# A change to a kernel

A Trainium2 kernel in Tile. Each change is traced through the code before it is run; then its result is given, and at the end why.

## The kernel

This version passes the check below.

~~~python
from contextlib import ExitStack
import concourse.bass as bass
import concourse.tile as tile
from concourse import mybir
from concourse.masks import make_identity, make_upper_triangular
from concourse._compat import with_exitstack
F32 = mybir.dt.float32
I32 = mybir.dt.int32
U32 = mybir.dt.uint32
AF = mybir.ActivationFunctionType
ALU = mybir.AluOpType
AX = mybir.AxisListType
PSUM = bass.MemoryType.PSUM
DRAM = bass.MemoryType.DRAM
P = 128
LN_EPS = 1e-5
NORM_EPS = 1e-6
@with_exitstack
def linear_attention_then_moe(
    ctx: ExitStack,
    tc: tile.TileContext,
    x: bass.AP,
    wqT: bass.AP,
    bq: bass.AP,
    wkT: bass.AP,
    bk: bass.AP,
    wvT: bass.AP,
    bv: bass.AP,
    woT: bass.AP,
    wgT: bass.AP,
    wgu: bass.AP,
    w2r: bass.AP,
    out: bass.AP,
):
    nc = tc.nc
    NT, HID = x.shape
    B = 2
    S = NT // B
    H = wqT.shape[1] // P
    KVW = wkT.shape[1]
    KVH = KVW // P
    GR = H // KVH
    C = HID // P
    E = wgT.shape[1]
    K = 8
    F2 = wgu.shape[1] // C
    F = F2 // 2
    FC = w2r.shape[1] // HID
    FR = F - P
    NR = 3
    NTILE = NT // P
    TB = 512
    NS = TB // P
    NBLK = S // TB
    CAP = NT
    BS = P
    LB = CAP // BS
    SNAP = 6
    N1 = 48
    assert N1 <= (SNAP * TB * K - E * (BS - 1)) // BS and N1 % 2 == 0
    NB = (NT * K + E * (BS - 1)) // BS
    NP1 = N1 // 2
    NP2 = (NB - N1 + 1) // 2
    GP2 = 60
    assert NP2 % GP2 == 0 and 2 * GP2 <= P
    dram = ctx.enter_context(tc.tile_pool(name="dram", bufs=1, space=DRAM))
    x1_d = dram.tile([NT, HID], F32, name="x1_d")
    xn_d = dram.tile([NT + P, HID], F32, name="xn_d")
    acc_d = [dram.tile([NT + P, HID], F32, name=f"acc_d{s}") for s in range(2)]
    nr_d = dram.tile([B * NBLK, KVH, GR * TB], F32, name="nr_d")
    list_d = dram.tile([E * CAP + BS, 2], F32, name="list_d")
    const = ctx.enter_context(tc.tile_pool(name="const", bufs=1))
    ident = const.tile([P, P], F32, name="ident")
    make_identity(nc, ident)
    tri = const.tile([P, P], F32, name="tri")
    make_upper_triangular(nc, tri, 1.0, diag=False)
    ones = const.tile([P, P], F32, name="ones")
    nc.vector.memset(ones, 1.0)
    eps_t = const.tile([P, 1], F32, name="eps_t")
    nc.vector.memset(eps_t, LN_EPS)
    def iota(name, shape, pattern, cm):
        with tc.tile_pool(name="tmp_" + name, bufs=1) as tmp:
            ti = tmp.tile(shape, I32, name=name + "_i")
            nc.gpsimd.iota(ti, pattern, base=0, channel_multiplier=cm)
            tf = const.tile(shape, F32, name=name)
            nc.vector.tensor_copy(tf, ti)
        return tf
    tok = iota("tok", [P, NTILE], [[P, NTILE]], 1)
    eidx = iota("eidx", [P, E], [[1, E]], 0)
    ebase = iota("ebase", [P, E], [[CAP, E]], 0)
    pidx = iota("pidx", [P, 1], [[0, 1]], 1)
    gcol = iota("gcol", [P, NP2 // GP2], [[GP2, NP2 // GP2]], 0)
    thr = iota("thr", [P, LB], [[BS, LB]], 0)
    route = ctx.enter_context(tc.tile_pool(name="route", bufs=1))
    rio = ctx.enter_context(tc.tile_pool(name="rio", bufs=2))
    rn = ctx.enter_context(tc.tile_pool(name="rn", bufs=3))
    x1p = ctx.enter_context(tc.tile_pool(name="x1p", bufs=NS + 1))
    sm = ctx.enter_context(tc.tile_pool(name="sm", bufs=3))
    cy = ctx.enter_context(tc.tile_pool(name="cy", bufs=2))
    ps_r = ctx.enter_context(tc.tile_pool(name="ps_r", bufs=1, space=PSUM))
    wg_sb = route.tile([P, C, E], F32, name="wg_sb")
    cnt1 = route.tile([P, E], F32, name="cnt1")
    def transpose_rows(psum, dst, src):
        pt = psum.tile([P, C, P], F32, tag="pt", name="pt")
        for c in range(C):
            nc.tensor.transpose(pt[:, c, :], src[:, c * P : (c + 1) * P], ident)
        nc.vector.tensor_copy(dst, pt)
    def ln_stats(pool, src):
        st = pool.tile([P, 6], F32, tag="st", name="st")
        nc.vector.bn_stats(st, src)
        mv = pool.tile([P, 2], F32, tag="mv", name="mv")
        nc.vector.bn_aggr(mv, st)
        rs = pool.tile([P, 1], F32, tag="rs", name="rs")
        nc.scalar.activation(rs, mv[:, 1:2], AF.Sqrt, bias=eps_t)
        nc.vector.reciprocal(rs, rs)
        return mv, rs
    carry = [None]
    def route_tile(i, xn):
        xnT = rn.tile([P, C, P], F32, tag="rn", name="xnT")
        transpose_rows(ps_r, xnT, xn)
        pl = ps_r.tile([P, E], F32, tag="pt", name="pl")
        for c in range(C):
            nc.tensor.matmul(pl, xnT[:, c, :], wg_sb[:, c, :], start=(c == 0), stop=(c == C - 1))
        nmx = sm.tile([P, 1], F32, tag="nmx", name="nmx")
        nc.vector.tensor_reduce(nmx, pl, AX.X, ALU.max, negate=True)
        sc = sm.tile([P, E], F32, tag="sc", name="sc")
        ssum = sm.tile([P, 1], F32, tag="ssum", name="ssum")
        nc.scalar.activation(sc, pl, AF.Exp, bias=nmx, accum_out=ssum)
        nc.vector.reciprocal(ssum, ssum)
        nc.vector.tensor_scalar_mul(sc, sc, ssum)
        top = sm.tile([P, K], F32, tag="top", name="top")
        nc.vector.max(top, sc)
        ti = sm.tile([P, K], U32, tag="ti", name="ti")
        nc.vector.max_index(ti, top, sc)
        e8 = sm.tile([P, K], F32, tag="e8", name="e8")
        nc.vector.tensor_copy(e8, ti)
        mk = sm.tile([P, E], F32, tag="mk", name="mk")
        nc.vector.match_replace(mk, top, sc, -1.0)
        nc.vector.tensor_single_scalar(mk, mk, 0.0, ALU.is_lt)
        pr = ps_r.tile([P, 2, E], F32, tag="pt", name="pr")
        nc.tensor.matmul(pr[:, 0, :], tri, mk, start=True, stop=True)
        nc.tensor.matmul(pr[:, 1, :], ones, mk, start=True, stop=True)
        tsum = sm.tile([P, 1], F32, tag="tsum", name="tsum")
        nc.vector.tensor_reduce(tsum, top, AX.X, ALU.add)
        nc.vector.reciprocal(tsum, tsum)
        tw = sm.tile([P, K, 2], F32, tag="tw", name="tw")
        nc.vector.tensor_copy(tw[:, :, 0], tok[:, i : i + 1].to_broadcast([P, K]))
        nc.vector.tensor_scalar_mul(tw[:, :, 1], top, tsum)
        before = ebase if carry[0] is None else carry[0]
        pos = sm.tile([P, E], F32, tag="pos", name="pos")
        nc.vector.tensor_add(pos, before, pr[:, 0, :])
        after = cy.tile([P, E], F32, tag="carry", name="after")
        nc.vector.tensor_add(after, before, pr[:, 1, :])
        carry[0] = after
        oh = sm.tile([P, K, E], F32, tag="oh", name="oh", bufs=2)
        nc.vector.tensor_tensor(
            oh,
            eidx.unsqueeze(1).to_broadcast([P, K, E]),
            e8.unsqueeze(2).to_broadcast([P, K, E]),
            ALU.is_equal,
        )
        nc.vector.tensor_mul(oh, oh, pos.unsqueeze(1).to_broadcast([P, K, E]))
        pos8 = sm.tile([P, K], F32, tag="pos8", name="pos8")
        nc.vector.tensor_reduce(pos8, oh, AX.X, ALU.add)
        pi = sm.tile([P, K], I32, tag="pi", name="pi")
        nc.vector.tensor_copy(pi, pos8)
        for k in range(K):
            nc.gpsimd.indirect_dma_start(
                out=list_d[:, :],
                out_offset=bass.IndirectOffsetOnAxis(ap=pi[:, k : k + 1], axis=0),
                in_=tw[:, k, :],
                in_offset=None,
            )
    def finish_tile(i, x1):
        rows = slice(i * P, (i + 1) * P)
        xr = rio.tile([P, HID], F32, tag="xr", name="xr")
        nc.sync.dma_start(xr, x[rows, :])
        nc.vector.tensor_add(x1, x1, xr)
        nc.sync.dma_start(x1_d[rows, :], x1)
        mv, rs = ln_stats(sm, x1)
        xn = rn.tile([P, HID], F32, tag="rn", name="xn")
        nc.vector.tensor_scalar(xn, x1, mv[:, 0:1], rs, ALU.subtract, ALU.mult)
        nc.sync.dma_start(xn_d[rows, :], xn)
        route_tile(i, xn)
    waiting = []
    def finish_next():
        if waiting:
            finish_tile(*waiting.pop(0))
    def blocks_of(pool, name, counts, shift):
        ge = rn.tile([P, E, LB // 2], F32, tag="rn", name="ge")
        nb = pool.tile([P, E, 2], F32, name=name + "_2")
        src = pool.tile([P, E], F32, name=name + "_c")
        nc.vector.tensor_scalar_add(src, counts, -float(shift))
        for o in range(2):
            ls = slice(o * LB // 2, (o + 1) * LB // 2)
            nc.vector.tensor_tensor(
                ge,
                src.unsqueeze(2).to_broadcast([P, E, LB // 2]),
                thr[:, ls].unsqueeze(1).to_broadcast([P, E, LB // 2]),
                ALU.is_gt,
            )
            nc.vector.tensor_reduce(nb[:, :, o], ge, AX.X, ALU.add)
        n = pool.tile([P, E], F32, name=name)
        nc.vector.tensor_add(n, nb[:, :, 0], nb[:, :, 1])
        return n
    def running_sum(pool, name, v):
        o = pool.tile([P, E], F32, name=name)
        nc.vector.tensor_tensor_scan(o, ones[:, :E], v, 0.0, ALU.mult, ALU.add)
        return o
    def plan_round(pool, nblk, offs, npair, gp, fixed, later=()):
        ng = npair // gp
        n2 = 2 * gp
        t = lambda name, w=ng: pool.tile([P, w], F32, name=name)
        incl = running_sum(pool, "incl", nblk)
        total = incl[:, E - 1 : E]
        half = t("half", 1)
        if fixed:
            assert fixed % 2 == 0
            nc.vector.memset(half, fixed / 2.0)
        else:
            evens = t("evens", npair)
            ev_i = rn.tile([P, npair], I32, tag="rn", name="ev_i")
            nc.gpsimd.iota(ev_i, [[2, npair]], base=0, channel_multiplier=0)
            nc.vector.tensor_copy(evens, ev_i)
            nc.vector.tensor_tensor(evens, evens, total.to_broadcast([P, npair]), ALU.is_lt)
            nc.vector.tensor_reduce(half, evens, AX.X, ALU.add)
        sec = t("sec", 1)
        nc.vector.tensor_single_scalar(sec, pidx, float(gp), ALU.is_ge)
        pin = t("pin", 1)
        nc.vector.scalar_tensor_tensor(pin, sec, -float(gp), pidx, ALU.mult, ALU.add)
        pair = t("pair")
        nc.vector.tensor_scalar(pair, gcol[:, :ng], pin, None, ALU.add)
        first = t("first", 1)
        nc.vector.tensor_mul(first, sec, half)
        blk = t("blk")
        nc.vector.tensor_scalar(blk, pair, first, None, ALU.add)
        def expert_of(name, b):
            le = pool.tile([P, ng, E], F32, name="le_" + name)
            nc.vector.tensor_tensor(
                le,
                incl.unsqueeze(1).to_broadcast([P, ng, E]),
                b.unsqueeze(2).to_broadcast([P, ng, E]),
                ALU.is_le,
            )
            ex = t("ex_" + name)
            nc.vector.tensor_reduce(ex, le, AX.X, ALU.add)
            nc.vector.tensor_scalar_min(ex, ex, float(E - 1))
            return le, ex
        le, ej = expert_of("j", blk)
        nc.vector.tensor_mul(le, le, nblk.unsqueeze(1).to_broadcast([P, ng, E]))
        lj = t("lj")
        nc.vector.tensor_reduce(lj, le, AX.X, ALU.add)
        nc.vector.tensor_sub(lj, blk, lj)
        if offs is not None:
            nc.vector.tensor_tensor(
                le,
                eidx.unsqueeze(1).to_broadcast([P, ng, E]),
                ej.unsqueeze(2).to_broadcast([P, ng, E]),
                ALU.is_equal,
            )
            nc.vector.tensor_mul(le, le, offs.unsqueeze(1).to_broadcast([P, ng, E]))
            oj = t("oj")
            nc.vector.tensor_reduce(oj, le, AX.X, ALU.add)
            nc.vector.tensor_add(lj, lj, oj)
        nc.vector.tensor_scalar_min(lj, lj, float(LB - 1))
        row = t("row")
        nc.vector.scalar_tensor_tensor(row, ej, float(LB), lj, ALU.mult, ALU.add)
        if not fixed:
            end = t("end", 1)
            nc.vector.tensor_sub(end, total, half)
            nc.vector.tensor_mul(end, end, sec)
            nc.vector.tensor_add(end, end, half)
            valid = t("valid")
            nc.vector.tensor_scalar(valid, blk, end, None, ALU.is_lt)
            nc.vector.tensor_scalar_add(row, row, -float(E * LB))
            nc.vector.tensor_mul(row, row, valid)
            nc.vector.tensor_scalar_add(row, row, float(E * LB))
        row_i = pool.tile([P, ng], I32, name="row_i")
        nc.vector.tensor_copy(row_i, row)
        blk2 = t("blk2")
        nc.vector.tensor_scalar_add(blk2, blk, -float(NR))
        _, e2 = expert_of("2", blk2)
        keep = t("keep")
        nc.vector.tensor_tensor(keep, ej, e2, ALU.is_equal)
        old = t("old")
        nc.vector.tensor_single_scalar(old, pair, float(NR), ALU.is_ge)
        nc.vector.tensor_mul(keep, keep, old)
        ew = t("ew")
        nc.vector.scalar_tensor_tensor(ew, keep, float(E), ej, ALU.mult, ALU.add)
        tid = pool.tile([P, ng, n2], I32, name="tid")
        wt = pool.tile([P, ng, n2], F32, name="wt")
        load = pool.tile([1, ng, n2], I32, name="load")
        lists = list_d.rearrange("(r f) o -> r (f o)", f=BS)
        order = ExitStack()
        for ins in later:
            order.enter_context(tc.issue_after(ins.ins))
        for g in range(ng):
            bl = rn.tile([P, BS, 2], F32, tag="rn", name="bl")
            nc.gpsimd.indirect_dma_start(
                out=bl[:n2].rearrange("p f o -> p (f o)"),
                out_offset=None,
                in_=lists,
                in_offset=bass.IndirectOffsetOnAxis(ap=row_i[:n2, g : g + 1], axis=0),
            )
            bt = rn.tile([P, 3, BS], F32, tag="rn", name="bt")
            nc.vector.tensor_copy(bt[:n2, :2, :], bl[:n2].rearrange("p f o -> p o f"))
            nc.vector.tensor_copy(bt[:n2, 2, :], ew[:n2, g : g + 1].to_broadcast([n2, P]))
            pt = ps_r.tile([P, 3, P], F32, tag="pt", name="pid")
            for o in range(3):
                nc.tensor.transpose(pt[:, o, :n2], bt[:n2, o, :], ident[:n2, :n2])
            nc.vector.tensor_copy(tid[:, g, :], pt[:, 0, :n2])
            nc.vector.tensor_copy(wt[:, g, :], pt[:, 1, :n2])
            nc.vector.tensor_copy(load[:, g, :], pt[:1, 2, :n2])
        order.close()
        return tid, wt, load
    with ExitStack() as actx:
        wts = actx.enter_context(tc.tile_pool(name="wts", bufs=1))
        xlp = actx.enter_context(tc.tile_pool(name="xlp", bufs=NBLK))
        mp = actx.enter_context(tc.tile_pool(name="mp", bufs=H))
        kva = actx.enter_context(tc.tile_pool(name="kva", bufs=1))
        sqp = actx.enter_context(tc.tile_pool(name="sqp", bufs=2 * GR + 2))
        nbp = actx.enter_context(tc.tile_pool(name="nbp", bufs=4))
        io = actx.enter_context(tc.tile_pool(name="io", bufs=5))
        lnp = actx.enter_context(tc.tile_pool(name="lnp", bufs=C))
        wk2 = actx.enter_context(tc.tile_pool(name="wk2", bufs=2))
        ps_acc = actx.enter_context(tc.tile_pool(name="ps_acc", bufs=NS, space=PSUM))
        ps_mm = actx.enter_context(tc.tile_pool(name="ps_mm", bufs=2, space=PSUM))
        ps_t = actx.enter_context(tc.tile_pool(name="ps_t", bufs=1, space=PSUM))
        wk_sb = wts.tile([P, C, KVW], F32, name="wk_sb")
        wv_sb = wts.tile([P, C, KVW], F32, name="wv_sb")
        wq_sb = wts.tile([P, C, H * P], F32, name="wq_sb")
        bk_sb = wts.tile([P, KVW], F32, name="bk_sb")
        bv_sb = wts.tile([P, KVH], F32, name="bv_sb")
        bq1_sb = wts.tile([P, H], F32, name="bq1_sb")
        nbq_sb = wts.tile([P, H], F32, name="nbq_sb")
        def load_key_weights():
            for c in range(C):
                nc.scalar.dma_start(wk_sb[:, c, :], wkT[c * P : (c + 1) * P, :])
            nc.scalar.dma_start(bk_sb, bk.to_broadcast([P, KVW]))
        def clear_lists():
            empty = lnp.tile([P, BS, 2], F32, tag="ln", name="empty")
            nc.vector.memset(empty, 0.0)
            slot = lnp.tile([P, BS], I32, tag="ln", name="slot")
            nc.gpsimd.iota(slot, [[1, BS]], base=NT, channel_multiplier=0)
            nc.vector.tensor_copy(empty[:, :, 0], slot)
            nz = E * CAP // (P * BS)
            nc.sync.dma_start(
                list_d[: E * CAP, :].rearrange("(p n f) o -> p n (f o)", p=P, n=nz),
                empty.rearrange("p f o -> p (f o)").unsqueeze(1).to_broadcast([P, nz, 2 * BS]),
            )
            nc.sync.dma_start(
                list_d[E * CAP :, :].rearrange("(p f) o -> p (f o)", p=1),
                empty[:1].rearrange("p f o -> p (f o)"),
            )
        def clear_accumulators(t):
            zero = x1p.tile([P, HID], F32, tag="x1", name="zero")
            nc.vector.memset(zero, 0.0)
            if t == 0:
                nc.sync.dma_start(xn_d[NT:, :], zero)
            n0, n1 = (NTILE + 1) * t // NBLK, (NTILE + 1) * (t + 1) // NBLK
            for d in acc_d:
                nc.sync.dma_start(
                    d[n0 * P : n1 * P, :].rearrange("(n p) f -> p n f", p=P),
                    zero.unsqueeze(1).to_broadcast([P, n1 - n0, HID]),
                )
        def load_other_weights(t):
            if t == 0:
                nc.scalar.dma_start(wv_sb, wvT.rearrange("(c p) n -> p c n", p=P))
                with nc.allow_non_contiguous_dma(reason="bias of the values, a column a head"):
                    nc.scalar.dma_start(bv_sb, bv.rearrange("o (g e) -> e (o g)", e=P))
            nc.scalar.dma_start(wq_sb[:, t, :], wqT[t * P : (t + 1) * P, :])
            if t == NBLK - 1:
                nc.scalar.dma_start(bq1_sb, bq)
                nc.vector.tensor_scalar_mul(nbq_sb, bq1_sb, -1.0)
                nc.vector.tensor_scalar_add(bq1_sb, bq1_sb, 1.0)
                nc.scalar.dma_start(wg_sb, wgT.rearrange("(c p) n -> p c n", p=P))
        assert C == NBLK
        def kv_block(b, t, gt, sks):
            r0 = b * S + t * TB
            xlT = xlp.tile([P, C, TB], F32, tag="xlT", name="xlT")
            for s in range(NS):
                xb = io.tile([P, HID], F32, tag="io", name="xb")
                ld = nc.sync.dma_start(xb, x[r0 + s * P : r0 + (s + 1) * P, :])
                mv, rs = ln_stats(sm, xb)
                xl = lnp.tile([P, HID], F32, tag="ln", name="xl")
                nc.vector.tensor_scalar(xl, xb, mv[:, 0:1], rs, ALU.subtract, ALU.mult)
                transpose_rows(ps_t, xlT[:, :, s * P : (s + 1) * P], xl)
                pk = ps_mm.tile([P, KVW], F32, tag="mm", name="pk")
                for c in range(C):
                    nc.tensor.matmul(pk, xlT[:, c, s * P : (s + 1) * P], wk_sb[:, c, :],
                                     start=(c == 0), stop=(c == C - 1))
                kt = wk2.tile([P, KVW], F32, tag="tmp", name="kt")
                nc.vector.tensor_add(kt, pk, bk_sb)
                ke = wk2.tile([P, KVW], F32, tag="qe", name="ke")
                nc.scalar.activation(ke, kt, AF.Relu, scale=-1.0)
                ex = nc.scalar.activation(ke, ke, AF.Exp, scale=-1.0)
                sk = wk2.tile([P, KVW], F32, tag="sk", name="sk")
                nc.vector.scalar_tensor_tensor(sk, kt, 0.0, ke, ALU.max, ALU.add)
                begin, end = t == 0 and s == 0, t == NBLK - 1 and s == NS - 1
                for c in range(C):
                    nc.tensor.matmul(gt[c], xl[:, c * P : (c + 1) * P], sk, start=begin, stop=end)
                if begin:
                    nc.gpsimd.tensor_copy(sks, sk)
                else:
                    nc.gpsimd.tensor_add(sks, sks, sk)
            return xlT, ld.ins, ex.ins
        def finish_kv(gt, sks):
            acc = kva.tile([P, KVH, 2, P], F32, tag="acc", name="kvacc")
            gs_sb = []
            for c in range(C):
                gc = lnp.tile([P, KVW], F32, tag="ln", name="gc")
                if c % 2:
                    nc.vector.tensor_copy(gc, gt[c])
                else:
                    nc.scalar.copy(gc, gt[c])
                gs_sb.append(gc)
            pr = ps_mm.tile([P, KVW], F32, tag="mm", name="pr")
            nc.tensor.matmul(pr, ones, sks, start=True, stop=True)
            ksr = wk2.tile([P, KVW], F32, tag="tmp", name="ksr")
            nc.scalar.copy(ksr, pr)
            pc = ps_mm.tile([P, KVH, P], F32, tag="mm", name="pc")
            for g in range(KVH):
                nc.tensor.matmul(pc[:, g, :], sks[:, g * P : (g + 1) * P], ones, start=True, stop=True)
            nc.vector.tensor_copy(acc[:, :, 1, :], pc)
            for g in range(KVH):
                gs = slice(g * P, (g + 1) * P)
                pg = ps_mm.tile([P, P], F32, tag="mm", name="pg")
                for c in range(C):
                    nc.tensor.matmul(pg, wv_sb[:, c, gs], gs_sb[c][:, gs],
                                     start=(c == 0), stop=(c == C - 1))
                nc.vector.scalar_tensor_tensor(acc[:, g, 0, :], ksr[:, gs], bv_sb[:, g : g + 1], pg,
                                               ALU.mult, ALU.add)
            return acc
        def fold_wo(acc):
            ms = []
            for h in range(H):
                wo = io.tile([P, HID], F32, tag="io", name="wo")
                nc.sync.dma_start(wo, woT[h * P : (h + 1) * P, :])
                pm = ps_mm.tile([P, HID], F32, tag="mm", name="pm")
                nc.tensor.matmul(pm, acc[:, h // GR, 0, :], wo, start=True, stop=True)
                m = mp.tile([P, HID], F32, tag="m", name="m")
                nc.scalar.copy(m, pm)
                ms.append(m)
            return ms
        def attn_block(b, t, xlT, ksum, ms):
            pa = [ps_acc.tile([P, HID], F32, tag="acc", name=f"acc{s}") for s in range(NS)]
            sq, sqn = {}, {}
            def stage_q(h):
                pq = ps_mm.tile([P, TB], F32, tag="mm", name="pq")
                for c in range(C):
                    nc.tensor.matmul(pq, wq_sb[:, c, h * P : (h + 1) * P], xlT[:, c, :],
                                     start=(c == 0), stop=(c == C - 1))
                qe = wk2.tile([P, TB], F32, tag="qe", name="qe")
                nc.scalar.activation(qe, pq, AF.Relu, bias=nbq_sb[:, h : h + 1], scale=-1.0)
                nc.scalar.activation(qe, qe, AF.Exp, scale=-1.0)
                sq[h] = sqp.tile([P, TB], F32, tag="sq", name="sq")
                nc.vector.scalar_tensor_tensor(sq[h], pq, bq1_sb[:, h : h + 1], qe, ALU.add, ALU.max)
            def stage_n(g):
                pn = ps_mm.tile([P, TB], F32, tag="mm", name="pn")
                w = P // GR
                for j in range(GR):
                    nc.tensor.matmul(pn[j * w : (j + 1) * w, :], ksum[:, g, 1, :w], sq[g * GR + j],
                                     start=True, stop=True)
                nr = wk2.tile([P, TB], F32, tag="tmp", name="nr")
                nc.vector.tensor_scalar_add(nr, pn, NORM_EPS)
                nc.vector.reciprocal(nr, nr)
                rows = nr_d[b * NBLK + t, g : g + 1, :]
                nc.sync.dma_start(rows.rearrange("o (j f) -> (o j) f", j=GR), nr[::w, :])
                for j in range(GR):
                    nb = nbp.tile([P, TB], F32, tag="nb", name="nb")
                    nc.sync.dma_start(nb, rows[:, j * TB : (j + 1) * TB].to_broadcast([P, TB]))
                    h = g * GR + j
                    sqn[h] = sq.pop(h)
                    nc.vector.tensor_mul(sqn[h], sqn[h], nb)
            def stage_o(h):
                a = sqn.pop(h)
                for s in range(NS):
                    nc.tensor.matmul(pa[s], a[:, s * P : (s + 1) * P], ms[h],
                                     start=(h == 0), stop=(h == H - 1))
            for h in range(H + 2 * GR):
                if h < H:
                    stage_q(h)
                if h < H and h % GR == GR - 1:
                    stage_n(h // GR)
                if h >= 2 * GR:
                    stage_o(h - 2 * GR)
                if h % GR == GR - 1:
                    finish_next()
            for s in range(NS):
                mv, rs = ln_stats(sm, pa[s])
                x1 = x1p.tile([P, HID], F32, tag="x1", name="x1")
                nc.vector.tensor_scalar(x1, pa[s], mv[:, 0:1], rs, ALU.subtract, ALU.mult)
                waiting.append(((b * S + t * TB) // P + s, x1))
        def key_state():
            gt = [ps_acc.tile([P, KVW], F32, tag="acc", name=f"gt{c}") for c in range(C)]
            return gt, kva.tile([P, KVW], F32, tag="sks", name="sks")
        load_key_weights()
        keys = key_state()
        xls = []
        for t in range(NBLK):
            xlT, ld, ex = kv_block(0, t, *keys)
            xls.append(xlT)
            with tc.issue_after(ld), tc.issue_after(ex):
                if t == 0:
                    clear_lists()
                clear_accumulators(t)
                load_other_weights(t)
        for b in range(B):
            acc = finish_kv(*keys)
            ms = fold_wo(acc)
            for t in range(NBLK):
                attn_block(b, t, xls[t], acc, ms)
                if b * NBLK + t == SNAP:
                    nc.vector.tensor_sub(cnt1, carry[0], ebase)
                    full = blocks_of(route, "full", cnt1, BS - 1)
                    upto = running_sum(route, "upto", full)
                    f1 = route.tile([P, E], F32, name="f1")
                    nc.vector.tensor_sub(f1, full, upto)
                    nc.vector.tensor_scalar(f1, f1, float(N1), 0.0, ALU.add, ALU.max)
                    nc.vector.tensor_tensor(f1, f1, full, ALU.min)
                    round1 = plan_round(route, f1, None, NP1, NP1, N1)
            if b + 1 < B:
                keys = key_state()
                xls = []
                for t in range(NBLK):
                    xls.append(kv_block(b + 1, t, *keys)[0])
                    finish_next()
    for _ in range(NS):
        finish_next()
    assert not waiting
    with ExitStack() as mctx:
        plan = mctx.enter_context(tc.tile_pool(name="plan", bufs=1))
        x1_sb = plan.tile([P, NTILE, HID], F32, name="x1_sb")
        pairs = ExitStack()
        wp = pairs.enter_context(tc.tile_pool(name="wp", bufs=1))
        xg_p = pairs.enter_context(tc.tile_pool(name="xg_p", bufs=4))
        hp = pairs.enter_context(tc.tile_pool(name="hp", bufs=3))
        ps_a = pairs.enter_context(tc.tile_pool(name="ps_a", bufs=2, space=PSUM))
        def weights(shape, name):
            return [[wp.tile(shape, F32, name=f"{name}{s}{r}") for r in range(NR)] for s in range(2)]
        w1b = weights([P, C * F2], "w1t")
        w2b = weights([P, 2, HID], "w2t")
        w2v = w2r.rearrange("r (c h) -> (r c) h", c=FC)
        pairs.enter_context(tc.manual_schedule(engines={mybir.EngineType.SP}))
        def run_pair(r, cols, tid, wt, load, xsrc):
            hh = hp.tile([P, 2, F], F32, tag="hh", name="hh")
            for s, c0 in enumerate(cols):
                w1t, w2t = w1b[s][r], w2b[s][r]
                ld = nc.sync.value_load(load[:, c0 : c0 + 1], min_val=0, max_val=2 * E - 1)
                ex = ld & (E - 1)
                skip = {"cond": ld < E, "bounds_check": "skip_entire_dma"}
                nc.sync.dma_start(w1t, wgu[bass.ds(ex * P, P), :], **skip)
                nc.sync.dma_start(w2t[:, 0, :], w2v[bass.ds(ex * F + s * FR, P), :], **skip)
                nc.sync.dma_start(w2t[s * FR : (s + 1) * FR, 1, :],
                                  w2v[bass.ds(ex * F + (1 - s) * P, FR), :], **skip)
                xg = xg_p.tile([P, HID], F32, tag="xg", name="xg")
                nc.gpsimd.indirect_dma_start(
                    out=xg, out_offset=None, in_=xsrc,
                    in_offset=bass.IndirectOffsetOnAxis(ap=tid[:, c0 : c0 + 1], axis=0),
                )
                px = ps_a.tile([P, C, P], F32, tag="xt", name="px")
                for c in range(C):
                    nc.tensor.transpose(px[:, c, :], xg[:, c * P : (c + 1) * P], ident)
                xgT = hp.tile([P, C, P], F32, tag="xgT", name="xgT")
                nc.vector.tensor_copy(xgT, px)
                pgu = ps_a.tile([P, F2], F32, tag="gu", name="pgu")
                for c in range(C):
                    nc.tensor.matmul(pgu, xgT[:, c, :], w1t[:, c * F2 : (c + 1) * F2],
                                     start=(c == 0), stop=(c == C - 1))
                hs = hp.tile([P, F], F32, tag="hs", name="hs")
                nc.scalar.activation(hs, pgu[:, :F], AF.Silu)
                nc.vector.tensor_mul(
                    hh[:, s, :].rearrange("p (k c) -> p c k", c=FC),
                    hs.rearrange("p (c k) -> p c k", c=FC),
                    pgu[:, F:].rearrange("p (c k) -> p c k", c=FC),
                )
            hf = hh.rearrange("p s f -> p (s f)")
            ph = ps_a.tile([P, 3, P], F32, tag="ht", name="ph", bufs=1)
            for c in range(3):
                nc.tensor.transpose(ph[:, c, :], hf[:, c * P : (c + 1) * P], ident)
            hT = hp.tile([P, 3, P], F32, tag="hT", name="hT")
            nc.vector.tensor_copy(hT, ph)
            py = [ps_a.tile([P, HID], F32, tag="y", name=f"py{s}") for s in range(2)]
            for s in range(2):
                nc.tensor.matmul(py[s], hT[:, 2 * s, :], w2b[s][r][:, 0, :],
                                 start=True, stop=False)
            for s in range(2):
                rows = slice(s * FR, (s + 1) * FR)
                mm = nc.tensor.matmul(py[s], hT[rows, 1, :], w2b[s][r][rows, 1, :],
                                      start=False, stop=True)
            for s, c0 in enumerate(cols):
                ysb = hp.tile([P, HID], F32, tag="ysb", name="ysb")
                nc.scalar.activation(ysb, py[s], AF.Copy, scale=wt[:, c0 : c0 + 1])
                sc = nc.gpsimd.indirect_dma_start(
                    out=acc_d[s][:, :],
                    out_offset=bass.IndirectOffsetOnAxis(ap=tid[:, c0 : c0 + 1], axis=0),
                    in_=ysb, in_offset=None, compute_op=ALU.add,
                )
            return mm, sc
        done = []
        for i in range(NP1):
            done.append(run_pair(i % NR, (i, NP1 + i), *(a[:, 0, :] for a in round1), xn_d[: SNAP * TB, :]))
        cnt = plan.tile([P, E], F32, name="cnt")
        nc.vector.tensor_sub(cnt, carry[0], ebase)
        nblk = blocks_of(plan, "nblk", cnt, 0)
        nc.vector.tensor_sub(nblk, nblk, f1)
        round2 = plan_round(plan, nblk, f1, NP2, GP2, None, done[2 * NP1 // 3])
        for i in range(NP2):
            g, jj = divmod(i, GP2)
            if i % 3 == 0 and i // 3 < NTILE:
                t = i // 3
                nc.sync.dma_start(x1_sb[:, t, :], x1_d[t * P : (t + 1) * P, :])
            run_pair((NP1 + i) % NR, (jj, GP2 + jj), *(a[:, g, :] for a in round2), xn_d[:, :])
        pairs.close()
        fin = mctx.enter_context(tc.tile_pool(name="fin", bufs=3))
        for i in range(0, NTILE, 2):
            rows = slice(i * P, (i + 2) * P)
            aa = fin.tile([P, 2, HID], F32, tag="aa", name="aa")
            nc.sync.dma_start(aa, acc_d[0][rows, :].rearrange("(n p) f -> p n f", p=P))
            ab = fin.tile([P, 2, HID], F32, tag="ab", name="ab")
            nc.sync.dma_start(ab, acc_d[1][rows, :].rearrange("(n p) f -> p n f", p=P))
            nc.vector.tensor_add(aa, aa, ab)
            mv = fin.tile([P, 2, 2], F32, tag="mv", name="mv2")
            for n in range(2):
                st = fin.tile([P, 6], F32, tag="st", name="st2")
                nc.vector.bn_stats(st, aa[:, n, :])
                nc.vector.bn_aggr(mv[:, n, :], st)
            rs = fin.tile([P, 2], F32, tag="rs", name="rs2")
            nc.scalar.activation(rs, mv[:, :, 1], AF.Sqrt, bias=eps_t)
            nc.vector.reciprocal(rs, rs)
            nm = fin.tile([P, 2], F32, tag="nm", name="nm")
            nc.vector.scalar_tensor_tensor(nm, mv[:, :, 0], -1.0, rs, ALU.mult, ALU.mult)
            for n in range(2):
                nc.scalar.activation(ab[:, n, :], aa[:, n, :], AF.Identity,
                                     bias=nm[:, n : n + 1], scale=rs[:, n : n + 1])
                nc.gpsimd.tensor_add(ab[:, n, :], ab[:, n, :], x1_sb[:, i + n, :])
            nc.scalar.dma_start(out[rows, :].rearrange("(n p) f -> p n f", p=P), ab)
def kernel(**inputs):
    import numpy as np
    import concourse.bacc as bacc
    from concourse.bass_utils import run_bass_kernel_spmd
    a = {n: np.asarray(v) for n, v in inputs.items()}
    hs = a["L0_attn_hidden_states"]
    b, s, hid = hs.shape
    w1, v1, w2 = a["L0_ffn_w1"], a["L0_ffn_v1"], a["L0_ffn_w2"]
    e, _, f = w1.shape
    d, fp = 128, 96
    c, fc = hid // d, f // fp
    w1v1 = np.concatenate([w1.reshape(e, c, d, f), v1.reshape(e, c, d, f)], axis=3)
    laid = {
        "x": hs.reshape(b * s, hid),
        "wqT": a["L0_attn_Wq"].T,
        "bq": a["L0_attn_bq"].reshape(-1, d).T,
        "wkT": a["L0_attn_Wk"].T,
        "bk": a["L0_attn_bk"].reshape(1, -1),
        "wvT": a["L0_attn_Wv"].T,
        "bv": a["L0_attn_bv"].reshape(1, -1),
        "woT": a["L0_attn_Wo"].T,
        "wgT": a["L0_ffn_wg"].T,
        "wgu": w1v1.transpose(0, 2, 1, 3).reshape(e * d, c * 2 * f),
        "w2r": w2.reshape(e, fc, fp, hid).transpose(0, 2, 1, 3).reshape(e * fp, fc * hid),
    }
    nc = bacc.Bacc("TRN2", target_bir_lowering=False, num_devices=1)
    arrays, args = {}, []
    for name, v in laid.items():
        v = np.ascontiguousarray(v)
        arrays[f"in_{name}_dram"] = v
        args.append(nc.dram_tensor(f"in_{name}_dram", v.shape, mybir.dt.from_np(v.dtype), kind="ExternalInput").ap())
    args.append(nc.dram_tensor("out_0_dram", (b * s, hid), F32, kind="ExternalOutput").ap())
    with tile.TileContext(nc) as tc:
        linear_attention_then_moe(tc, *args)
    r = run_bass_kernel_spmd(nc, [arrays], core_ids=[0])
    return r.results[0]["out_0_dram"].reshape(b, s, hid)
~~~

## The check

Each version is built for the chip and then run in the instruction-level simulator with its race detector on. The run must end, and the outputs must be finite and agree with the reference within bounds. A version can fail by a data race, a semaphore race, a deadlock, NaN or inf, wrong values, a read of memory that it has not written, or a refusal by the build. The simulator fills memory that was never written with NaN and refuses most reads of bytes that still belong to an earlier tile. Tile gives a tile its slot at its first write; tiles of one tag take their slots in the order in which the code first writes them, while other ready work may be reordered; a deadlock over slots is found when the kernel is built.

## Change 1, to the kernel above

~~~diff
--- before.py
+++ after.py
@@ -63,6 +63,8 @@
     NP2 = (NB - N1 + 1) // 2
     GP2 = 60
     assert NP2 % GP2 == 0 and 2 * GP2 <= P
+    PARTS = [(NT * K // BS - N1) // 2, 8, 2, 2, 2, 2]
+    assert sum(PARTS) == NP2
     dram = ctx.enter_context(tc.tile_pool(name="dram", bufs=1, space=DRAM))
     x1_d = dram.tile([NT, HID], F32, name="x1_d")
     xn_d = dram.tile([NT + P, HID], F32, name="xn_d")
@@ -312,7 +314,7 @@
             nc.vector.tensor_copy(wt[:, g, :], pt[:, 1, :n2])
             nc.vector.tensor_copy(load[:, g, :], pt[:1, 2, :n2])
         order.close()
-        return tid, wt, load
+        return tid, wt, load, half
     with ExitStack() as actx:
         wts = actx.enter_context(tc.tile_pool(name="wts", bufs=1))
         xlp = actx.enter_context(tc.tile_pool(name="xlp", bufs=NBLK))
@@ -542,8 +544,8 @@
         w2b = weights([P, 2, HID], "w2t")
         w2v = w2r.rearrange("r (c h) -> (r c) h", c=FC)
         pairs.enter_context(tc.manual_schedule(engines={mybir.EngineType.SP}))
-        def run_pair(r, cols, tid, wt, load, xsrc):
-            hh = hp.tile([P, 2, F], F32, tag="hh", name="hh")
+        def prepare(r, cols, tid, wt, load, xsrc):
+            xgTs = []
             for s, c0 in enumerate(cols):
                 w1t, w2t = w1b[s][r], w2b[s][r]
                 ld = nc.sync.value_load(load[:, c0 : c0 + 1], min_val=0, max_val=2 * E - 1)
@@ -561,8 +563,14 @@
                 px = ps_a.tile([P, C, P], F32, tag="xt", name="px")
                 for c in range(C):
                     nc.tensor.transpose(px[:, c, :], xg[:, c * P : (c + 1) * P], ident)
-                xgT = hp.tile([P, C, P], F32, tag="xgT", name="xgT")
+                xgT = hp.tile([P, C, P], F32, tag="xgT", name="xgT", bufs=6)
                 nc.vector.tensor_copy(xgT, px)
+                xgTs.append(xgT)
+            return xgTs
+        def run_pair(r, cols, tid, wt, load, xgTs):
+            hh = hp.tile([P, 2, F], F32, tag="hh", name="hh")
+            for s, xgT in enumerate(xgTs):
+                w1t = w1b[s][r]
                 pgu = ps_a.tile([P, F2], F32, tag="gu", name="pgu")
                 for c in range(C):
                     nc.tensor.matmul(pgu, xgT[:, c, :], w1t[:, c * F2 : (c + 1) * F2],
@@ -599,20 +607,35 @@
             return mm, sc
         done = []
         for i in range(NP1):
-            done.append(run_pair(i % NR, (i, NP1 + i), *(a[:, 0, :] for a in round1), xn_d[: SNAP * TB, :]))
+            pair = (i % NR, (i, NP1 + i), *(a[:, 0, :] for a in round1[:3]))
+            done.append(run_pair(*pair, prepare(*pair, xn_d[: SNAP * TB, :])))
         cnt = plan.tile([P, E], F32, name="cnt")
         nc.vector.tensor_sub(cnt, carry[0], ebase)
         nblk = blocks_of(plan, "nblk", cnt, 0)
         nc.vector.tensor_sub(nblk, nblk, f1)
         round2 = plan_round(plan, nblk, f1, NP2, GP2, None, done[2 * NP1 // 3])
-        for i in range(NP2):
+        np2 = plan.tile([P, 1], I32, name="np2")
+        nc.vector.tensor_copy(np2, round2[3])
+        np2 = nc.values_load(np2[:1, :], min_val=0, max_val=NP2)
+        def pair2(i):
             g, jj = divmod(i, GP2)
-            if i % 3 == 0 and i // 3 < NTILE:
-                t = i // 3
-                nc.sync.dma_start(x1_sb[:, t, :], x1_d[t * P : (t + 1) * P, :])
-            run_pair((NP1 + i) % NR, (jj, GP2 + jj), *(a[:, g, :] for a in round2), xn_d[:, :])
+            return (NP1 + i) % NR, (jj, GP2 + jj), *(a[:, g, :] for a in round2[:3])
+        def second_round(i0, n):
+            ready = prepare(*pair2(i0), xn_d[:, :])
+            for i in range(i0, i0 + n):
+                if i % 3 == 0 and i // 3 < NTILE:
+                    t = i // 3
+                    nc.sync.dma_start(x1_sb[:, t, :], x1_d[t * P : (t + 1) * P, :])
+                now, ready = ready, prepare(*pair2(i + 1), xn_d[:, :]) if i + 1 < i0 + n else None
+                run_pair(*pair2(i), now)
+        second_round(0, PARTS[0])
+        with ExitStack() as asked:
+            for k in range(1, len(PARTS)):
+                i0 = sum(PARTS[:k])
+                asked.enter_context(tc.If(np2 > i0))
+                second_round(i0, PARTS[k])
         pairs.close()
-        fin = mctx.enter_context(tc.tile_pool(name="fin", bufs=3))
+        fin = mctx.enter_context(tc.tile_pool(name="fin", bufs=7))
         for i in range(0, NTILE, 2):
             rows = slice(i * P, (i + 2) * P)
             aa = fin.tile([P, 2, HID], F32, tag="aa", name="aa")
~~~

### Trace

1. The hunks, in order.
- Adds `PARTS` and an assert against `NP2`.
- `plan_round` also returns `half`.
- The head of `run_pair` becomes `prepare`: weight DMAs into `w1b`/`w2b` ring `r`, gather `xg`, PSUM tag "xt".
- Tag "xgT" goes from 3 to 6 bufs; `run_pair` takes `xgTs`.
- Round 1 calls `prepare`, then `run_pair`. `np2` is loaded into registers. Round 2 prefetches one pair ahead and is cut into parts, five of them under nested `tc.If`. The `x1_sb` loads move into `second_round`.
- `fin` goes from 3 to 7 bufs.

2. Shapes. `C == NBLK` with `TB = 512`, and PSUM tiles `[P, HID]` fill one bank, so HID = 512, C = 4, S = 2048, NT = 4096, NTILE = 32. The two `w2t` loads cover P + FR rows, and `hf` is 3·P = 2F, so F = 192, FR = 64, F2 = 384. E is not printed. With E = 64: NB = (32768 + 8128)//128 = 319, NP2 = 272//2 = 136, and 136 % 60 = 16, which breaks the passing assert `NP2 % GP2 == 0`. With E = 32: NB = (32768 + 4064)//128 = 287, NP2 = 240//2 = 120, which holds; the `N1` assert gives (24576 − 4064)//128 = 160 ≥ 48. So E = 32, NP2 = 120, ng = 2.

3. Does the new assert hold? PARTS[0] = (256 − 48)//2 = 104, and 104 + 8 + 2 + 2 + 2 + 2 = 120 = NP2. The parts start at 0, 104, 112, 114, 116, 118.

4. Do the skipped pairs hold work? `half` counts evens 0, 2, …, 238 below `total`, so half = ceil(total/2). First-section blocks are valid for `blk < half`; second-section blocks are `pair + half < total`, so pair < total − half ≤ half. Pairs at or above `half` point to row `E * LB`, the empty list with weight 0 and slots NT onward. The blocks number at least 256 − 48 = 208 and at most 287 − 48 = 239, so half lies in 104..120. `np2 > i0` runs a part whenever pair i0 is valid. Nesting is sound: if np2 ≤ 104 it is also ≤ 112. Nothing real is dropped.

5. The `np2` path. `tensor_copy(np2, round2[3])` converts an integer-valued F32 `[P,1]` to I32 on VectorE, SBUF to SBUF, legal. `half` for round 2 comes from pool `plan`, written by `tensor_reduce(half, evens, …)`; round 1's `half` is in `route`, a separate pool. The value fits `max_val=NP2`. The body of `values_load` is not printed.

6. Do all `x1_sb` loads still run? They fire for i = 0, 3, …, 93 (t = 0..31), all below 104, in the unconditional part. At i = 105, 105//3 = 35 ≥ 32, so no load sits under an If, and the final read `x1_sb[:, i + n, :]` finds every tile written.

7. Does the prefetch overwrite weights still needed? At trip i the code traces `prepare(i+1)` before `run_pair(i)`. The rings are (24 + i + 1) % 3 and (24 + i) % 3. Trip 0: prepare(0) ring 0, prepare(1) ring 1, run(0) ring 0. Trip 2: prepare(3) writes ring 0, last read by run(0); run(2) reads ring 2. Trip 103: no prefetch, since `i + 1 < i0 + n` fails; run(103) uses ring 127 % 3 = 1. Part 1 starts with prepare(104), ring 2, last read by run(101). The written ring was always last read by run(i−2), traced earlier, so the access history orders write after read, and the read in run(i+1) after the write.

8. Does the skip of a weight load stay true? `keep` holds where `ej == e2` for the block NR earlier and `pair >= NR`; pair i−3 uses the same ring and ran before, because parts run in order with none left out between. Pairs 0..2 of round 2 reload. The logic is the same as before and meets no gap.

9. Slots of "xgT". At trip i the two tiles of pair i are live while prepare(i+1) writes two more: 4 live of 6. With 3 slots the fourth write would have needed a release from run(i); `bufs=6` closes it. Tile k+6 belongs to pair i+3 and takes a slot freed by run(i), which depends on nothing from pair i+3. At each part's end `ready` is None, so no xgT tile crosses an If boundary.

10. Slots of "xt" and "xg". `px` (2 slots) is freed by `tensor_copy(xgT, px)`, which needs only an xgT slot; `xg` (4 slots) is freed by its transposes. PSUM banks: ps_r 1, xt 2, gu 2, ht 1, y 2 = 8, unchanged.

11. SP queue under `manual_schedule`. Its order is: loads for pair i+1, after the `x1_sb` load of trip i. A weight DMA for pair i+1 waits on matmuls of run(i−2), whose weights were issued earlier on the same queue, so no cycle forms. On GpSimd the gather for i+1 neighbours the scatter for i; the gather reads `xn_d`, the scatter accumulates into `acc_d[s]`, disjoint tensors. Successive scatters into one `acc_d[s]` keep their traced order and dependencies. How `manual_schedule` combines with an If block is not printed.

12. SBUF while `pairs` is open, per partition: x1_sb 64 KiB; wp 6·6 + 6·4 = 60 KiB; xg 8; hp: hh 4.5, xgT 12 (was 6), hs 2.25, hT 4.5, ysb 6; rio 4, rn 6, x1p 10, sm about 4, const about 2, route about 3, plan about 5. Total about 196 KiB. The Trainium skill, page "SBUF — State Buffer", gives about 208 KiB usable on trn2, leaving some 12 KiB.

13. `fin` after `pairs.close()`: aa 7·4 + ab 7·4 = 56 KiB plus small tiles, against about 97 KiB released. It fits. The final reads of `acc_d` come after the If blocks, which schedule as units; whether a block runs or is skipped, all scatters traced before precede these loads.

14. Weighing. No step led to a certain fault. The riskiest new access is the prefetched weight DMA into `w1b[s][r]`/`w2b[s][r]`, closed by `(NP1 + i) % NR` with NR = 3 and a lookahead of one; next is the xgT ring, closed by `bufs=6`. The remaining risk lies in unprinted builder behaviour for nested `tc.If` within `manual_schedule` and in the space margin, either of which would show as a refusal. The version is expected to pass.

Verdict before the run: it passes the check (chance of passing: 70 in 100).

### Result

The version passed the check. It also gave the right result on a Trainium2 chip.

## Why change 1 passed

A near version deadlocked:

~~~text
DeadlockException: Deadlock detected!
Tile xgT_19007 (needed by I-18985, BassTileConditionalBlock from kernel.py::633) is waiting for a slot of tag 'xgT' (without tag= or offset=, a tile's tag is its name) of pool 'hp' (bufs=4); only 2 of that tag's slots are held (by xgT_18286, xgT_18309), but this control-flow block can't start until as many are free as its body uses.
If the tiles on a line above must be live at the same time, raise bufs= for their tag or give some of them another tag.
  line 694, in kernel: with tile.TileContext(nc) as tc:
~~~

From that version to this one:

~~~diff
--- before.py
+++ after.py
@@ -564,5 +564,5 @@
                 for c in range(C):
                     nc.tensor.transpose(px[:, c, :], xg[:, c * P : (c + 1) * P], ident)
-                xgT = hp.tile([P, C, P], F32, tag="xgT", name="xgT", bufs=4)
+                xgT = hp.tile([P, C, P], F32, tag="xgT", name="xgT", bufs=6)
                 nc.vector.tensor_copy(xgT, px)
                 xgTs.append(xgT)
@@ -621,19 +621,18 @@
             g, jj = divmod(i, GP2)
             return (NP1 + i) % NR, (jj, GP2 + jj), *(a[:, g, :] for a in round2[:3])
-        def second_round(i0, n, ready, more):
+        def second_round(i0, n):
+            ready = prepare(*pair2(i0), xn_d[:, :])
             for i in range(i0, i0 + n):
                 if i % 3 == 0 and i // 3 < NTILE:
                     t = i // 3
                     nc.sync.dma_start(x1_sb[:, t, :], x1_d[t * P : (t + 1) * P, :])
-                now = ready or prepare(*pair2(i), xn_d[:, :])
-                ready = prepare(*pair2(i + 1), xn_d[:, :]) if more or i + 1 < i0 + n else None
+                now, ready = ready, prepare(*pair2(i + 1), xn_d[:, :]) if i + 1 < i0 + n else None
                 run_pair(*pair2(i), now)
-            return ready
-        ready = second_round(0, PARTS[0], None, True)
+        second_round(0, PARTS[0])
         with ExitStack() as asked:
             for k in range(1, len(PARTS)):
                 i0 = sum(PARTS[:k])
                 asked.enter_context(tc.If(np2 > i0))
-                ready = second_round(i0, PARTS[k], ready, False)
+                second_round(i0, PARTS[k])
         pairs.close()
         fin = mctx.enter_context(tc.tile_pool(name="fin", bufs=7))
~~~

The riskiest place was the "xgT" ring at the entry of a `tc.If`; the message does not say which of the five nested blocks could not start. The rule comes from the message: a control-flow block "can't start until as many are free as its body uses".

In the near version, `second_round(0, PARTS[0], None, True)` prefetched pair 104 on its last trip and returned it as `ready`. Its two tiles are read only by `run_pair` inside the first If. They are the only xgT tiles written before any block and read inside one, so the two that the message names, xgT_18286 and xgT_18309, must be these. They held 2 of `bufs=4` slots. In the first If, part 1 writes pairs 105..111, 14 tiles with one pair of lookahead, and the parts nested in it write more; by the message, the waiting block needed more than the 2 free slots. The held slots were not freed before that block, so it could never start, and the build reported the deadlock.

In the passing version, `ready = prepare(*pair2(i0), xn_d[:, :])` opens each part, and `if i + 1 < i0 + n else None` ends the lookahead at the part's last pair. Every xgT tile is written and read inside one part, so all 6 slots can be freed before an If starts. The prefetch line also stands here, and that bound protects it. Whether `bufs=6` alone, or the boundary change with `bufs=4`, would pass was not run.

The trace in hindsight. The forecast was right. Step 9 decided it: "At each part's end `ready` is None, so no xgT tile crosses an If boundary." It named that fact without the block-entry rule that the near version's message gives, and credited `bufs=6` with the in-part count of 4 live tiles. Steps 5 and 11 rested on unprinted lines, `values_load` and `manual_schedule` combined with `tc.If`. Step 2 inferred E = 32 from an assert, and step 12 rested on rough pool sizes. The pass settles the doubts about nested If and SBUF space, and the chip run gave the right result.

To carry over. When a lookahead loop is cut into parts under `tc.If`, check that no prefetched tile is written before the block and read only inside it. Such a tile keeps its slot, and a block whose body needs more slots of that tag than are then free may never start.
